# Node-table lookup on TensorE: operand precision, SBUF placement of the table, marks and codes, and the waits around them

A Trainium2 kernel in raw Bass, reviewed for correctness before it was run.

## The reference

~~~python
import numpy as np
import jax
import jax.numpy as jnp
def _softmax(x, axis=-1):
    return jax.nn.softmax(x, axis=axis)
def _gelu(x):
    return jax.nn.gelu(x, approximate=True)
def _silu(x):
    return jax.nn.silu(x)
def _sigmoid(x):
    return jax.nn.sigmoid(x)
def _layernorm(x, axis=-1, eps=1e-05):
    m = jnp.mean(x, axis=axis, keepdims=True)
    v = jnp.var(x, axis=axis, keepdims=True)
    return (x - m) / jnp.sqrt(v + eps)
def _scatter_add(tgt, idx, src, axis=0):
    return tgt.at[idx].add(src)
def _segment_sum(src, seg, n):
    return jax.ops.segment_sum(src, seg, n)
kernel_name = 'mk_gnn_ffn_d1_gnn_r8_c4d39d'
def setup_inputs(seed: int=0):
    np.random.seed(seed)
    _w = jnp.asarray
    def _rec_inputs():
        import jax
        import jax.numpy as jnp
        _gk = jax.random.key(seed)
        x = -0.0003713 + 1 * jax.random.normal(jax.random.fold_in(_gk, 1), (6250, 256), jnp.float32)
        _s = jax.random.randint(jax.random.fold_in(_gk, 2), (100000,), 0, 6250, jnp.int32)
        _d = jax.random.randint(jax.random.fold_in(_gk, 3), (100000,), 0, 6250, jnp.int32)
        _loop = jnp.arange(6250, dtype=jnp.int32)
        src = jnp.concatenate([_s, _d, _loop])
        dst = jnp.concatenate([_d, _s, _loop])
        _o = jnp.argsort(dst, stable=True)
        src = src[_o]
        dst = dst[_o]
        return (x, src, dst)
    x, src, dst = _rec_inputs()
    def _L0_gnn_setup():
        import jax, jax.numpy as jnp
        import numpy as np
        N = 6250
        E = 100000
        H = 8
        CPH = 16
        IN = 256
        OUT = 256
        NEG = 0.2
        EPS = 1e-05
        def _gat_conv(x, W, att_src, att_dst, bias, src, dst):
            xw = (x @ W).reshape(N, H, CPH)
            a_s = jnp.einsum('nhc,hc->nh', xw, att_src)
            a_d = jnp.einsum('nhc,hc->nh', xw, att_dst)
            loop = jnp.arange(N)
            src = jnp.concatenate([src, loop])
            dst = jnp.concatenate([dst, loop])
            e = jax.nn.leaky_relu(a_s[src] + a_d[dst], NEG)
            m = jax.ops.segment_max(e, dst, num_segments=N)
            p = jnp.exp(e - m[dst])
            s = jax.ops.segment_sum(p, dst, num_segments=N)
            alpha = p / s[dst]
            out = jax.ops.segment_sum(xw[src] * alpha[:, :, None], dst, num_segments=N)
            return out.reshape(N, H * CPH) + bias
        key = jax.random.key(seed)
        ks = jax.random.split(key, 12)
        x = jax.random.normal(ks[0], (N, IN), dtype=jnp.float32)
        row = jax.random.randint(ks[1], (E,), 0, N)
        off = jax.random.randint(ks[2], (E,), 1, N)
        col = (row + off) % N
        edge_index = jnp.stack([row, col], axis=0).astype(jnp.int64)
        g = 1.0 / np.sqrt(IN)
        def gat_params(k):
            k1, k2, k3 = jax.random.split(k, 3)
            W = jax.random.normal(k1, (IN, H * CPH), dtype=jnp.float32) * g
            a_s = jax.random.normal(k2, (H, CPH), dtype=jnp.float32) * 0.1
            a_d = jax.random.normal(k3, (H, CPH), dtype=jnp.float32) * 0.1
            b = jnp.zeros((H * CPH,), dtype=jnp.float32)
            return (W, a_s, a_d, b)
        W0, as0, ad0, b0 = gat_params(ks[3])
        W1, as1, ad1, b1 = gat_params(ks[4])
        gamma = jnp.ones((OUT,), dtype=jnp.float32)
        beta = jnp.zeros((OUT,), dtype=jnp.float32)
        return {'x': x, 'edge_index': edge_index, 'W0': W0, 'as0': as0, 'ad0': ad0, 'b0': b0, 'W1': W1, 'as1': as1, 'ad1': ad1, 'b1': b1, 'gamma': gamma, 'beta': beta}
    _L0_gnn_all = _L0_gnn_setup()
    _L0_gnn_in = {k: v for k, v in _L0_gnn_all.items() if k in ('W0', 'as0', 'ad0', 'b0', 'W1', 'as1', 'ad1', 'b1', 'gamma', 'beta')}
    del _L0_gnn_all
    def _L0_ffn_setup():
        import jax, jax.numpy as jnp
        import numpy as np
        TOP_K = 2
        key = jax.random.key(seed)
        ks = jax.random.split(key, 4)
        B, L, D, H, E = (8, 512, 256, 1024, 8)
        s = 0.02
        return {'x': jax.random.normal(ks[0], (B, L, D), jnp.float32), 'Wg': jax.random.normal(ks[1], (D, E), jnp.float32) * s, 'bg': jnp.zeros((E,), jnp.float32), 'W1': jax.random.normal(ks[2], (E, D, H), jnp.float32) * s, 'b1': jnp.zeros((E, H), jnp.float32), 'W2': jax.random.normal(ks[3], (E, H, D), jnp.float32) * s, 'b2': jnp.zeros((E, D), jnp.float32)}
    _L0_ffn_all = _L0_ffn_setup()
    _L0_ffn_in = {k: v for k, v in _L0_ffn_all.items() if k in ('Wg', 'bg', 'W1', 'b1', 'W2', 'b2')}
    del _L0_ffn_all
    return {'x': x, 'src': src, 'dst': dst, 'L0_gnn_W0': _L0_gnn_in['W0'], 'L0_gnn_as0': _L0_gnn_in['as0'], 'L0_gnn_ad0': _L0_gnn_in['ad0'], 'L0_gnn_b0': _L0_gnn_in['b0'], 'L0_gnn_W1': _L0_gnn_in['W1'], 'L0_gnn_as1': _L0_gnn_in['as1'], 'L0_gnn_ad1': _L0_gnn_in['ad1'], 'L0_gnn_b1': _L0_gnn_in['b1'], 'L0_gnn_gamma': _L0_gnn_in['gamma'], 'L0_gnn_beta': _L0_gnn_in['beta'], 'L0_ffn_Wg': _L0_ffn_in['Wg'], 'L0_ffn_bg': _L0_ffn_in['bg'], 'L0_ffn_W1': _L0_ffn_in['W1'], 'L0_ffn_b1': _L0_ffn_in['b1'], 'L0_ffn_W2': _L0_ffn_in['W2'], 'L0_ffn_b2': _L0_ffn_in['b2']}
def reference(x, src, dst, L0_gnn_W0, L0_gnn_as0, L0_gnn_ad0, L0_gnn_b0, L0_gnn_W1, L0_gnn_as1, L0_gnn_ad1, L0_gnn_b1, L0_gnn_gamma, L0_gnn_beta, L0_ffn_Wg, L0_ffn_bg, L0_ffn_W1, L0_ffn_b1, L0_ffn_W2, L0_ffn_b2):
    import jax
    import jax.numpy as jnp
    def _L0_gnn_ref(x, edge_index, W0, as0, ad0, b0, W1, as1, ad1, b1, gamma, beta):
        import jax, jax.numpy as jnp
        import numpy as np
        N = 6250
        E = 100000
        H = 8
        CPH = 16
        IN = 256
        OUT = 256
        NEG = 0.2
        EPS = 1e-05
        def _gat_conv(x, W, att_src, att_dst, bias, src, dst):
            xw = (x @ W).reshape(N, H, CPH)
            a_s = jnp.einsum('nhc,hc->nh', xw, att_src)
            a_d = jnp.einsum('nhc,hc->nh', xw, att_dst)
            loop = jnp.arange(N)
            src = jnp.concatenate([src, loop])
            dst = jnp.concatenate([dst, loop])
            e = jax.nn.leaky_relu(a_s[src] + a_d[dst], NEG)
            m = jax.ops.segment_max(e, dst, num_segments=N)
            p = jnp.exp(e - m[dst])
            s = jax.ops.segment_sum(p, dst, num_segments=N)
            alpha = p / s[dst]
            out = jax.ops.segment_sum(xw[src] * alpha[:, :, None], dst, num_segments=N)
            return out.reshape(N, H * CPH) + bias
        row, col = (edge_index[0], edge_index[1])
        h0 = _gat_conv(x, W0, as0, ad0, b0, row, col)
        nr, nc = (row[col], col[col])
        loop = jnp.arange(N)
        nr = jnp.concatenate([nr, loop])
        nc = jnp.concatenate([nc, loop])
        h1 = _gat_conv(x, W1, as1, ad1, b1, nr, nc)
        out = jnp.concatenate([h0, h1], axis=-1)
        out = out + x
        mu = out.mean(-1, keepdims=True)
        var = out.var(-1, keepdims=True)
        return (out - mu) / jnp.sqrt(var + EPS) * gamma + beta
    def _L0_ffn_ref(x, Wg, bg, W1, b1, W2, b2):
        import jax, jax.numpy as jnp
        import numpy as np
        TOP_K = 2
        B, L, D = x.shape
        E = W1.shape[0]
        xf = x.reshape(-1, D)
        gate_logits = xf @ Wg + bg
        top_w, top_i = jax.lax.top_k(gate_logits, TOP_K)
        top_w = jax.nn.softmax(top_w, axis=-1)
        w_dense = jnp.sum(jax.nn.one_hot(top_i, E, dtype=xf.dtype) * top_w[..., None], axis=1)
        out = jnp.zeros_like(xf)
        for e in range(E):
            h = jax.nn.gelu(xf @ W1[e] + b1[e], approximate=False)
            out = out + w_dense[:, e:e + 1] * (h @ W2[e] + b2[e])
        return out.reshape(B, L, D)
    edge_index = jnp.stack([src, dst])
    x = x + _L0_gnn_ref(_layernorm(x, axis=-1), edge_index, L0_gnn_W0, L0_gnn_as0, L0_gnn_ad0, L0_gnn_b0, L0_gnn_W1, L0_gnn_as1, L0_gnn_ad1, L0_gnn_b1, L0_gnn_gamma, L0_gnn_beta)
    x = x + _L0_ffn_ref(_layernorm(x, axis=-1)[None], L0_ffn_Wg, L0_ffn_bg, L0_ffn_W1, L0_ffn_b1, L0_ffn_W2, L0_ffn_b2)[0]
    return x
_drawn_inputs = setup_inputs
def setup_inputs(seed=0):
    import zlib
    import numpy as np
    out = dict(_drawn_inputs(seed))
    spreads = {'L0_gnn_b0': (0.0, 0.1),
     'L0_gnn_b1': (0.0, 0.1),
     'L0_gnn_gamma': (1.0, 0.2),
     'L0_gnn_beta': (0.0, 0.1),
     'L0_ffn_bg': (0.0, 0.301),
     'L0_ffn_b1': (0.0, 0.575),
     'L0_ffn_b2': (0.0, 0.1)}
    factors = {'L0_gnn_ad0': 5.261, 'L0_gnn_as1': 8.0, 'L0_gnn_ad1': 8.0}
    for name, (base, spread) in spreads.items():
        noise = np.random.default_rng([zlib.crc32(name.encode()), seed]).standard_normal(out[name].shape)
        drawn = base * np.exp(spread * noise) if base else spread * noise
        out[name] = jnp.asarray(drawn.astype(out[name].dtype))
    for name, factor in factors.items():
        out[name] = (out[name] * factor).astype(out[name].dtype)
    return out
~~~

## The kernel before

This version passed the check below.

Parts that the change does not touch are left out, as marked.

~~~python
from contextlib import ExitStack
import numpy as np
import concourse.bass as bass
from concourse import mybir
F32 = mybir.dt.float32
I32 = mybir.dt.int32
ALU = mybir.AluOpType
ACT = mybir.ActivationFunctionType
AX = mybir.AxisListType
P = 128
N = 6250
D = 256
NT = -(-N // P)
NP = NT * P
TAIL = N - (NT - 1) * P
E = 206250
HD = 8
CH = 16
F = HD * CH
C = -(-(E - NP) // P)
EP = NP + C * P
J = 31
ZJ = 62
ZT = EP // P
NB = -(-C // J)
CL = C - (NB - 1) * J
NS = 3
L = J + 1
HL = 8 * L
ENT = 9
J1 = NP // P
ROWT = F + HD
ROWS = F + 2 * HD
BLK = 275
NBLK = E // BLK
BIG = 1e30
NEX = 8
HID = 1024
KD = D // P
MH = HID // P
SLOTS = (2 * N + NEX * (P - 1)) // P
SKIP = 1 << 20
EPS = 1e-5
RB = 4
WR = 2 * ROWT + 4 * HD
GRP = 7
NG = NT // GRP
CO = (7, 14, 14, 14)
AT = (0, 7, 21, 35)
NA = len(CO)
WA = max(CO) + 1
TO = NS * J * ROWS
XO = TO + ROWS * L
REG = NP + P
ROWP = D + 4
AW = 38048
FIX = 5
BIASED_IN = ((0, 2), (0, 2), (1, 2), (1, 2), (2, 1), (3, 2), (3, 2))
OWN_ORDER = ((1, 0), (1, 1), (1, 2), (1, 3), (1, 4), (0, 0), (0, 1), (0, 2), (1, 5), (0, 3), (1, 6), (0, 4), (0, 5), (0, 6))
NOWN = 3
MAGIC = 12582912.0
SBUF_TOP = 229344
ROOM = 9088
CODES_AT = 8704
AHEAD = 2 * GRP
PEEL = 8
ZROW = 2
ZFIRST = 14
PEC = 3
PARTS = 2
PE0, PE1 = 10, NB - 1
TABLE_AT = 5
SPLIT_AT = 8
NPC = PEC * (PE1 - PE0)
LEV = 17
TPL = 3
MIDDLE = float(LEV * P // 2)
UPPER_BITS = -(1 << 12)
SPLITS = (((0, 13), (13, 12)), ((25, 12), (37, 12)))
LEVEL_ORDER = (0, LEV - 1, *range(1, LEV - 1))
STRETCHES = ((0, 5), (5, 9), (9, 13), (13, 17))
FIX_B = 7
assert SLOTS % 2 == 1 and FIX_B + 1 < PE0 - 1
assert NBLK * BLK == E and NG * GRP == NT and (NB + NA) % NS == 1 and sum(CO) == J1 and max(CO) * 2 * ROWS <= J * ROWS
assert CL + 1 <= WA and PEC < CL and 2 * HD * WA <= HL and 2 * ROWS * WA <= ROWS * L and ZT % ZJ == 0 and ZT * P == EP
def bc(ap, shape):
    return ap.to_broadcast(shape)
def build(nc, x, src, dst, W0, as0, ad0, b0, W1, as1, ad1, b1, gamma, beta, Wg, bg, eW1, eb1, eW2, eb2, out):
    ctx = ExitStack()
    with ctx:
        def sb(name, shape, dt=F32):
            return ctx.enter_context(nc.sbuf_tensor(name, shape, dt))
        def sem(name):
            return ctx.enter_context(nc.semaphore(name))
        def dram(name, shape, dt=F32):
            return nc.dram_tensor(name, shape, dt, kind="Internal").ap()
# ... lines 97 to 99 left out
        adt = dram("adt", [NP, 2 * HD])
        srcp = dram("srcp", [P, C], I32)
        adstart = dram("adstart", [EP, 2 * HD])
        state = [dram("state0", [EP, ROWS]), dram("state1", [NP, ROWS])]
        degd = dram("degd", [NP, 1])
        hbd = dram("hbd", [NG, P, GRP * D])
        placed = dram("placed", [NEX * REG + P + 2 * P, ROWP])
        xkept = dram("xkept", [NG, P, GRP * D])
        code_type = mybir.dt.float16
        codes = dram("codes", [NPC, P], code_type)
        states0 = state[0][NP:EP, :].rearrange("(p j) r -> p (j r)", p=P)
        states_a = [a[0:NP, :].rearrange("(p j) r -> p (j r)", p=P) for a in state]
        adstart_all = adstart.rearrange("(p j) r -> p (j r)", p=P)
        adstart_a = adstart[0:NP, :].rearrange("(p j) h -> p (j h)", p=P)
        adstart_c = adstart[NP:EP, :].rearrange("(p j) r -> p (j r)", p=P)
        room_at = -(-(SBUF_TOP - nc.sbuf_bytes_remaining) // 32) * 32
        room = sb("room", [P, ROOM])
        arena_at = -(-(SBUF_TOP - nc.sbuf_bytes_remaining) // 32) * 32
        AR = sb("AR", [P, AW])
        G = [AR[:, s * J * ROWS:(s + 1) * J * ROWS].rearrange("p (j r) -> p j r", r=ROWS) for s in range(NS)]
        pair_rows = [AR[:, s * J * ROWS:s * J * ROWS + max(CO) * 2 * ROWT].rearrange("p (j r) -> p j r", r=2 * ROWT) for s in range(NS)]
        def pair_states(s, n, k):
            return AR[:, s * J * ROWS + k * n * ROWS:s * J * ROWS + (k + 1) * n * ROWS]
        T2 = AR[:, TO:TO + ROWS * L]
        TS = T2.rearrange("p (f l) -> p f l", l=L)
        X = AR[:, XO:XO + NT * D].rearrange("p (t d) -> p t d", d=D)
        FB = XO + NT * D
        rounded = mybir.dt.float32r
        part_size = NT * ROWT
        table_parts = nc.alloc_sbuf_tensor_at("table_parts", [P, PARTS, part_size], rounded, offset=arena_at + 4 * XO, align_bytes=4)
        onehot = nc.alloc_sbuf_tensor_at("onehot", [P, LEV, PEC * P], rounded, offset=room_at, align_bytes=4)
        at = FB + PARTS * part_size - NT * D
        column_codes = [a.bitcast(code_type) for a in (AR[:, at:at + PEC * P // 2], room[:, CODES_AT:CODES_AT + PEC * P // 2])]
        assert at + PEC * P // 2 <= FB + 1152 and LEV * PEC * P <= CODES_AT and CODES_AT + PEC * P // 2 <= ROOM and LEV * TPL >= NT
        zero = room[:, 0:1024]
        ident = sb("ident", [P, P])
        ones = sb("ones", [P, P])
        shf = sb("shf", [P, P])
        wrap = sb("wrap", [P, P])
        tri = sb("tri", [P, P])
        pidx = sb("pidx", [P, 1])
        pcol = sb("pcol", [P, 1])
        aside = sb("aside", [P, 2])
        nid = sb("nid", [P, NT])
        nidh = sb("nidh", [P, NT])
        e8 = sb("e8", [P, HD])
# ... lines 146 to 206 left out
        ps = [ctx.enter_context(nc.psum_tensor(f"ps{i}", [P, 512], F32)) for i in range(8)]
# ... lines 208 to 241 left out
        chunk_adst_gathered = [sem("chunk_adst_gathered_b"), sem("chunk_adst_gathered_a")]
        degrees_moved_then_table_loaded = sem("degrees_moved_then_table_loaded")
        idx_loaded = [sem(f"idx_loaded{s}") for s in range(NS)]
        adst_loaded = [sem(f"adst_loaded{s}") for s in range(NS)]
        adst_turned = sem("adst_turned")
        batch_gathered = [sem(f"batch_gathered{s}") for s in range(NS)]
        batch_stored = [sem(f"batch_stored{s}") for s in range(NS)]
        weight_diffs_ready = sem("weight_diffs_ready")
        decay_diffs_ready = sem("decay_diffs_ready")
        weights_ready = sem("weights_ready")
        decays_ready = sem("decays_ready")
        entry_used = sem("entry_used")
        searched_by_act = sem("searched_by_act")
        codes_loaded = [sem(f"codes_loaded{s}") for s in range(2)]
        levels_used = sem("levels_used")
        columns_taken = sem("columns_taken")
        parts_ready = sem("parts_ready")
        rows_copied = sem("rows_copied")
        cleared_then_node_half = sem("cleared_then_node_half")
        links_then_codes_ready = sem("links_then_codes_ready")
        last_states_spread = sem("last_states_spread")
        lasts_then_degrees_turned = sem("lasts_then_degrees_turned")
        chunks_turned = sem("chunks_turned")
        carry_diffs_ready = sem("carry_diffs_ready")
        carry_exps_ready = sem("carry_exps_ready")
        carries_summed = sem("carries_summed")
        carries_turned = sem("carries_turned")
        fix_rows_gathered = sem("fix_rows_gathered")
        fix_diffs_ready = sem("fix_diffs_ready")
# ... lines 271 to 353 left out
        V = nc.vector
        KO = 2 * J * ROWS
# ... lines 356 to 359 left out
        HB = NBLK // 2
        HJ = NBLK // 2 + 1
# ... lines 362 to 381 left out
        AI = [a.rearrange("p (h l) -> p h l", l=L) for a in AI2]
        same = cut(5820, C)
        column_banks = (ps[1], ps[5], ps[6])
        VIEW = {}
        for w, heads in ((L, HD), (WA, HD), (WA, 2 * HD)):
            n = heads * w
            flat = {"Z": cut(1152, n), "W": cut(1152 + HL, n), "R": cut(1152 + 2 * HL, n), "M": ps[2][:, 0:n], "N": ps[2][:, HL:HL + n], "E": ps[3][:, 0:n],
                    "RM": ps[3][:, HL:HL + n], "WP": ps[7][:, 0:n], "T": T2[:, 0:(heads // HD) * ROWS * w], "A0": cut(4880, n), "A1": cut(4880 + HL, n), "A2": cut(4880 + 2 * HL, n)}
            VIEW[w, heads] = {k: (a, a.rearrange("p (h l) -> p h l", l=w)) for k, a in flat.items()}
        eb2_flat = eb2b.rearrange("p e d -> p (e d)")
        own_pair_flat = own_pair.rearrange("p s t r -> p (s t r)")
        scores_flat = scores.rearrange("p t h -> p (t h)")
        degree_rows = share_of.rearrange("p a b c t h -> p (a b c t h)")[0:NT, 0:P]
        staging = room[:, 0:part_size]
        def repeats(w):
            return 512 // (HD * w)
        def feature_scans(w):
            return CH // repeats(w)
        def decays(w, k=0):
            return ps[4 + k][:, 0:repeats(w) * HD * w]
        def scans(q):
            return q * ENT
        def by_channel(a):
            return a.rearrange("p (c h) -> p h c", h=HD)
        def natural(a):
            return a.rearrange("p (h c) -> p h c", h=HD)
        assert 1152 + 3 * HL <= 1920 and 1920 + NS * J * 2 * HD <= 3408 and 4880 + NS * HL <= 5820 and 5820 + C <= AW - FB
        blk = AR[0:1, FB + 5832:FB + 5832 + NBLK]
        blk_raw = AR[0:1, FB + 5832 + NBLK:FB + 5832 + 2 * NBLK].bitcast(I32)
        assert 5832 + 2 * NBLK <= 5820 + C
# ... lines 412 to 430 left out
        LINK = (1, 1, 0)
        REP = (1, 0, 0)
        FIX_COLUMN = (1, 2, 0)
        FIX_STATE = (1, 0, 0)
        assert 3552 + 4 * F <= 4064
        GD = GRP * D
# ... lines 437 to 465 left out
        UP_AFTER = ((2, 0), (3, 2), (4, 3), (5, 4))
# ... lines 467 to 472 left out
        def _(sp):
            with nc.allow_non_contiguous_dma(reason="small tables, once"):
# ... lines 475 to 509 left out
                sp.wait_ge(starts_then_degrees_ready, NG + 1)
                sp.dma_start(degd.rearrange("(t p) a -> t (p a)", p=P), degree_rows).then_inc(degrees_moved_then_table_loaded, 16)
                sp.wait_ge(degrees_moved_then_table_loaded, 16)
                sp.dma_start(deg1[:, :], degd.rearrange("(p j) a -> p (j a)", p=P)).then_inc(degrees_moved_then_table_loaded, 16)
                sp.wait_ge(adst_scattered, 16 * NT)
                def load_piece_adst(q):
# ... lines 516 to 527 left out
                def fetch_codes(b):
                    if b == PE0:
                        sp.wait_ge(lists_stored, 32)
                        sp.wait_ge(x_rows_stored, 16 * NG)
                        sp.wait_ge(biased_stored, 16 * NG)
                    n = PEC * (b - PE0) * P
                    sp.dma_start(column_codes[b % 2], flat_codes[n:n + PEC * P].partition_broadcast(P)).then_inc(codes_loaded[b % 2], 16)
                def fetch_and_store(b):
                    sp.wait_ge(rows_copied, NA + b + 1)
# ... lines 537 to 558 left out
                def own(i):
                    k, g = OWN_ORDER[i]
                    if i >= NOWN:
                        was, h = OWN_ORDER[i - NOWN]
                        sp.wait_ge((conv_sum_ready, conv2_half_ready)[was], h + 1)
                    sp.dma_start(own_rows[i % NOWN], tab[k][g * GRP * P:(g + 1) * GRP * P, :].rearrange("(t p) r -> p t r", p=P)).then_inc(own_loaded[i % NOWN], 16)
                for b in range(NB):
                    if 1 <= b < PEEL:
                        g = b - 1
                        sp.wait_ge(biased_ready, 2 * (g + 1))
                        sp.dma_start(hbd[g], norm_again.rearrange("p t d -> p (t d)")).then_inc(biased_stored, 16)
                        sp.dma_start(xkept[g], X[:, g * GRP:(g + 1) * GRP, :].rearrange("p t d -> p (t d)")).then_inc(x_rows_stored, 16)
                    if b == TABLE_AT:
                        sp.wait_ge(x_rows_stored, 16 * TABLE_AT)
                        sp.wait_ge(adstart_cleared, 16 * (ZT // ZJ))
                        sp.wait_ge(zeros_then_pads_stored, 16)
                        sp.wait_ge(adst_stored, 16)
                        for q in range(RB):
                            sp.wait_ge(row_stored[q], 16 * (-(-(NT - q) // RB)))
                        sp.wait_ge(degrees_moved_then_table_loaded, 32)
                        sp.dma_start(staging.rearrange("p (t r) -> p t r", r=ROWT), tab[0].rearrange("(t p) r -> p t r", p=P)).then_inc(degrees_moved_then_table_loaded, 16)
                    if b == FIX + 1:
                        sp.wait_ge(links_then_codes_ready, 3)
                        sp.dma_start(codes.rearrange("c p -> p c"), code_out).then_inc(lists_stored, 16)
                    if b == NB - 1:
                        sp.wait_ge(levels_used, len(STRETCHES) * (PE1 - PE0))
                        for i in range(NOWN):
                            own(i)
                        sp.wait_ge(batch_stored[1], stored_count(1))
                        for g in range(2):
                            biased(g)
                    fetch_and_store(b)
                sp.wait_ge(batch_stored[2], stored_count(2))
# ... lines 592 to 610 left out
                for g in range(NG):
# ... lines 612 to 621 left out
                    if g >= 1:
                        sp.wait_ge(x_rows_stored, 16 * (NG + g))
                    sp.dma_start(out[g * GRP * P:(g + 1) * GRP * P, :].rearrange("(t p) d -> p t d", p=P), X[:, g * GRP:(g + 1) * GRP, :]).then_inc(x_rows_stored, 16)
                    for e, h in UP_AFTER:
                        if g == h:
# ... lines 627 to 635 left out
                sp.dma_start(placed[NEX * REG:NEX * REG + P, :], padrow[:, :]).then_inc(zeros_then_pads_stored, 16)
                sp.wait_ge(x_rows_stored, 32 * NG)
                for i in range(3):
                    sp.wait_ge(tokens_placed[i], 16 * 2 * GRP * (2 if i + 4 < NG - 1 else 1))
# ... lines 640 to 665 left out
        def _(pool):
# ... lines 667 to 760 left out
            def last_states2(n, a=0, z=GRP):
                if n >= 4 and a == 0:
                    pool.wait_ge(conv2_half_ready, n - 3)
                for t in range(a, z):
                    pool.indirect_dma_start(out=states2[n % 4][:, t, :], out_offset=None, in_=state[1],
                                            in_offset=bass.IndirectOffsetOnAxis(ap=node_index[:, 3, n * GRP + t:n * GRP + t + 1], axis=0)).then_inc(states2_gathered[n % 4], 16)
            pool.wait_ge(biased_stored, 16 * NG)
            pool.wait_ge(zeros_then_pads_stored, 16)
            pool.wait_ge(fix_rows_stored, 32)
            pool.wait_ge(levels_used, len(STRETCHES) * (PE1 - PE0))
            for n in range(4):
                last_states2(n)
# ... lines 773 to 812 left out
        def _(act):
            S = nc.scalar
# ... lines 815 to 833 left out
            def within(t):
                act.wait_ge(block_gathered[t % AHEAD], 16 * (t // AHEAD + 1))
                S.activation(blkrow[t % AHEAD], blkrow[t % AHEAD].bitcast(I32), ACT.Sign, bias=nidh[:, t:t + 1], scale=-1.0, accum_out=node_count[:, 1, t:t + 1]).then_inc(block_counted, 1)
            def search_signs(t):
                k = sum(act_searches(q) for q in range(t))
                if k >= len(sign_junk):
                    act.wait_ge(searched_by_act, k - len(sign_junk) + 1)
                S.activation(sign_junk[k % len(sign_junk)], firsts, ACT.Sign, bias=nidh[:, t:t + 1], scale=-1.0, accum_out=node_count[:, 0, t:t + 1]).then_inc(searched_by_act, 1)
            act.wait_ge(cleared_then_node_half, 2)
            act.wait_ge(block_firsts_ready, 3)
# ... lines 844 to 866 left out
            def turn_adst(b, w=L):
# ... lines 868 to 870 left out
                if b == 0:
                    act.wait_ge(chunk_adst_gathered[0], 16)
                    S.copy(to[:, :, 1], chunk_adst[:, 0, 0:HD])
                    first = 1
                S.copy(to[:, :, 1 + first:n + 1], adst_in[:, s, first:n, 0, :].rearrange("p j h -> p h j")).then_inc(adst_turned, 1)
            def turn_piece_adst(q):
                s, n = q % NS, CO[q]
                act.wait_ge(adst_loaded[s], 16 * (q // NS + 1))
                to, first = VIEW[WA, 2 * HD][f"A{s}"][1], 0
                if q == 0:
                    act.wait_ge(chunk_adst_gathered[1], 16)
                    S.copy(to[:, :, 1], chunk_adst[:, 1, :])
                    first = 1
                S.copy(to[:, :, 1 + first:n + 1], adst_in[:, s, first:n].rearrange("p j k h -> p (k h) j")).then_inc(adst_turned, 1)
            def piece_weights(q):
                n = CO[q]
                W, WP, TS = (VIEW[WA, 2 * HD][k][1] for k in ("W", "WP", "T"))
# ... lines 888 to 900 left out
            def copy_piece_back(q):
                n, TS = CO[q], VIEW[WA, 2 * HD]["T"][1]
                for k in range(2):
# ... lines 904 to 906 left out
                    last = S.copy(rows_out[:, :, F:ROWS], TS[:, k * ROWS + F:(k + 1) * ROWS, 1:n + 1].rearrange("p f j -> p j f"))
                last.then_inc(rows_copied, 1)
            def batch_weights(b, w=L):
                q, n = NA + b, cols(b)
                W, WP, TS = (VIEW[w, HD][k][1] for k in ("W", "WP", "T"))
# ... lines 912 to 923 left out
            def copy_back(b, w=L):
                q, s, n = NA + b, slot(b), cols(b)
                TS = VIEW[w, HD]["T"][1]
# ... lines 927 to 932 left out
            def normalise_again(g):
                if g >= 1:
                    act.wait_ge(biased_stored, 16 * g)
                for t in range(GRP):
                    n = g * GRP + t
                    last = S.activation(norm_again[:, t, :], X[:, n, :], ACT.Identity, bias=nmr[:, n:n + 1], scale=rstd[:, n:n + 1])
                last.then_inc(norm_again_ready, 1)
            act.wait_ge(cleared_then_node_half, 3)
            turn_piece_adst(0)
            for q in range(NA):
                piece_weights(q)
                if q + 1 < NA:
                    turn_piece_adst(q + 1)
                else:
                    turn_adst(0)
                piece_decays(q)
                copy_piece_back(q)
            def mark_stretch(b, i):
                n, (first, end) = b - PE0, STRETCHES[i]
                if i == 0:
                    act.wait_ge(parts_ready, len(SPLITS))
                    act.wait_ge(codes_loaded[b % 2], 16 * (n // 2 + 1))
                if n >= 1:
                    act.wait_ge(levels_used, len(STRETCHES) * (n - 1) + i + 1)
                for a in range(first, end):
                    v = LEVEL_ORDER[a]
                    last = S.activation(onehot[:, a, :], column_codes[b % 2], ACT.Abs, bias=minus_code[:, v:v + 1])
                last.then_inc(marked_by_act, 1)
                count = 2 * (len(STRETCHES) * n + i) + 1
                act.wait_ge(marked_by_act, count)
                S.activation(onehot[:, first:end, :], onehot[:, first:end, :], ACT.Relu, bias=1.0, scale=-1.0).then_inc(marked_by_act, 1)
            def whole_batch(b, w=L, next_w=L):
                if 1 <= b < PEEL:
# ... lines 966 to 998 left out
            for g in range(NG):
                deviations(g, 0)
                for t in range(GRP):
                    last = S.activation(halves[g][:, t, :], halves[g][:, t, :], ACT.Identity, bias=group_scale[:, 2, t:t + 1], scale=group_scale[:, 1, t:t + 1])
                last.then_inc(group_normalised, 1)
                if g >= 1:
                    act.wait_ge(gate_diff_ready, g)
# ... lines 1006 to 1019 left out
                for t in range(0, GRP, 2):
                    for q in range(t, min(t + 2, GRP)):
                        last = row_of(q)
                    last.then_inc(first_rows_ready, 1)
                    if t >= 2:
                        turned_copy(t - 2)
# ... lines 1026 to 1028 left out
            def gelu(i, s):
# ... lines 1030 to 1032 left out
                for h in range(2):
                    act.wait_ge(hidden_half_ready, i * 4 + (2 * s + h + 1))
                    for m in range(h * MH // 2, (h + 1) * MH // 2):
                        last = S.activation(hsT[s][:, m, :], ps[2 * s + h][:, (m % 4) * P:(m % 4 + 1) * P], ACT.Gelu, bias=bcur[:, s, m:m + 1])
                last.then_inc(gelu_ready, 1)
            for s in range(2):
                gelu(0, s)
# ... lines 1040 to 1044 left out
        def _(pe):
            T = nc.tensor
            pe.wait_ge(constants_made, 2)
            pe.wait_ge(block_firsts_ready, 1)
            for q in range(2):
                mm = T.matmul(ps[6 + q][:, 0:HB], ones[0:1, :], blk[:, q * HB:(q + 1) * HB], start=True, stop=True)
            mm.then_inc(block_firsts_ready, 1)
            def project(t):
                pe.wait_ge(norm_turned_copied, t + 1)
# ... lines 1054 to 1057 left out
                for k in range(KD):
                    mm = T.matmul(ps[2 + t % 2][:, 0:WR], hT[:, t % 2, k * P:(k + 1) * P], Wc[:, k, :], start=(k == 0), stop=(k == KD - 1))
                mm.then_inc(projected, 1)
            def shift_counts(g):
                pe.wait_ge(counts_ready, g + 1)
# ... lines 1063 to 1066 left out
            for t in range(NT):
                pe.wait_ge(norm_ready, t + 1)
                if t >= 2:
                    pe.wait_ge(norm_turned_copied, t - 1)
                for k in range(KD):
                    mm = T.transpose(ps[t % 2][:, k * P:(k + 1) * P], hrow[:, t % 2, k * P:(k + 1) * P], ident[:, :])
                mm.then_inc(norm_turned, 1)
                if t >= 1:
                    project(t - 1)
                for n in range(NG):
                    if t == count_step(n) + 1:
                        shift_counts(n)
            project(NT - 1)
            def product(bank, mark, a, k):
                v = LEVEL_ORDER[a]
                w = TPL * ROWT
                z = min(w, NT * ROWT - v * w)
                return T.matmul(bank[:, 0:z], mark, table_parts[:, k, v * w:v * w + z], start=(a == 0 and k == 0), stop=(a == LEV - 1 and k == PARTS - 1))
            def columns(b, i):
                n, (first, end) = b - PE0, STRETCHES[i]
                if i == 0 and n >= 1:
                    pe.wait_ge(columns_taken, n)
                pe.wait_ge(marked_by_act, 2 * (len(STRETCHES) * n + i + 1))
                for a in range(first, end):
                    for c in range(PEC):
                        for k in range(PARTS):
                            mm = product(column_banks[c], onehot[:, a, c * P:(c + 1) * P], a, k)
                mm.then_inc(levels_used, 1)
            pe.wait_ge(edge_lists_used, 1)
            T.matmul(ps[1][:, 0:2], shf[:, :], ends[:, 0:2], start=True, stop=False)
            T.matmul(ps[1][:, 0:1], wrap[:, :], ends[:, 1:2], start=False, stop=True).then_inc(lasts_then_degrees_turned, 1)
            pe.wait_ge(starts_then_degrees_ready, NG)
            T.transpose(ps[6][0:NT, 0:P], node_count[:, 4, :], ident[:, :]).then_inc(lasts_then_degrees_turned, 1)
            def chain(n):
                pe.wait_ge(last_states_spread, n + 1)
                pe.wait_ge(links_then_codes_ready, 1)
                if n >= 1:
                    pe.wait_ge(fix_rows_ready, n)
                lk, k = sml[:, 8 + LINK[n]:9 + LINK[n]], REP[n]
                T.matmul(ps[0][:, 0:P], bc(lk, [P, P]), ident[:, :], start=True, stop=True)
                T.matmul(ps[0][:, P:2 * P], rep[:, k, 1, :], ident[:, :], start=True, stop=True)
                T.matmul(ps[0][:, 2 * P:3 * P], rep[:, k, 0, :], ident[:, :], start=True, stop=True)
                T.matmul(ps[0][:, 3 * P:4 * P], lasts[n][:, 0:F], ident[:, :], start=True, stop=True).then_inc(chunks_turned, 1)
                pe.wait_ge(carries_summed, n + 1)
                for q in range(3):
                    mm = T.transpose(ps[1][:, q * P:(q + 1) * P], chunk_run[:, q, 0:P], ident[:, :])
                mm.then_inc(carries_turned, 1)
            for n in range(2):
                chain(n)
            pe.wait_ge(parts_ready, len(SPLITS))
            for b in range(PE0, PE1):
                for i in range(len(STRETCHES)):
                    columns(b, i)
            chain(2)
            def ranks(g):
                pe.wait_ge(mask_ready, g + 1)
                mk = route_of[:, 3, :, :].rearrange("p t e -> p (t e)")
                T.matmul(ps[7][:, 0:GRP * NEX], tri[:, :], mk, start=True, stop=False)
                for d in range(1, GRP):
                    T.matmul(ps[7][:, d * NEX:GRP * NEX], ones[:, :], mk[:, 0:(GRP - d) * NEX], start=False, stop=False)
                T.matmul(ps[7][:, 0:GRP * NEX], ones[:, :], bc(mask_sum[:, g, :].unsqueeze(1), [P, GRP, NEX]), start=False, stop=False)
                T.matmul(ps[7][:, 0:GRP * NEX], ones[0:1, :], bc(e8r[0:1, :].unsqueeze(1), [1, GRP, NEX]), start=False, stop=True).then_inc(ranks_ready, 1)
# ... lines 1129 to 1136 left out
            for g in range(NG):
                if g >= 1:
                    ranks(g - 1)
                for t in range(0, GRP, 2):
                    w = min(2, GRP - t)
                    pe.wait_ge(first_rows_ready, g * 4 + t // 2 + 1)
                    for q in range(w):
                        for k in range(KD):
                            mm = T.transpose(ps[(t // 2) % 2][:, (q * KD + k) * P:(q * KD + k + 1) * P], pr[g % 4][:, t + q, k * P:(k + 1) * P], ident[:, :])
                    mm.then_inc(tokens_turned, 1)
                    if t >= 2:
                        logits(g, t - 2)
# ... lines 1149 to 1152 left out
            def turn(s):
                for k in range(KD):
                    mm = T.transpose(ps[4][:, k * P:(k + 1) * P], xs[:, s, k * P:(k + 1) * P], ident[:, :])
                mm.then_inc(tile_turned, 1)
            def up(s, t):
                for h in range(2):
                    pe.wait_ge(w1_half_ready, t * 2 + (h + 1))
                    for m in range(MH // 2):
                        for k in range(KD):
                            mm = T.matmul(ps[2 * s + h][:, m * P:(m + 1) * P], w1_cur[:, k, (h * 4 + m) * P:(h * 4 + m + 1) * P], xsT[:, s, k, :],
                                          start=(k == 0), stop=(k == KD - 1))
                    mm.then_inc(hidden_half_ready, 1)
            def down(s, e):
                for m in range(MH):
                    mm = T.matmul(ps[5][:, 0:D], hsT[s][:, m, :], AR[:, bass.ds(e * (MH * D) + (NEX * KD * HID + m * D), D)],
                                  start=(m == 0), stop=(m == MH - 1))
                mm.then_inc(answer_product_ready, 1)
            pe.wait_ge(pads_then_tiles_ready, 2)
            pe.wait_ge(tile_loaded[0], 16)
# ... lines 1172 to 1198 left out
        def _(dve):
# ... lines 1200 to 1301 left out
            for k, to in enumerate((F, 2 * F + HD)):
                last = V.tensor_tensor(Wc[:, :, 2 * ROWT + (2 + k) * HD:2 * ROWT + (3 + k) * HD], Wc[:, :, to:to + HD],
                                       Wc[:, :, 2 * ROWT + k * HD:2 * ROWT + (k + 1) * HD], ALU.add)
            last.then_inc(att_weights_ready, 1)
            for t in range(GRP):
                gather_stats(t)
# ... lines 1308 to 1352 left out
            def scan_piece(p, more):
# ... lines 1354 to 1356 left out
                WP, T, TS = view["WP"][1], view["T"][0], view["T"][1]
# ... lines 1358 to 1370 left out
                dd()
                V.tensor_tensor(W[:, :, js], Z[:, :, js], RM[:, :, js], ALU.subtract).then_inc(weight_diffs_ready, 1)
                if p >= 1:
                    dve.wait_ge(rows_copied, p)
# ... lines 1375 to 1392 left out
                for k in range(2):
                    dve.wait_ge(decays_ready, 2 * p + k + 1)
                    a = (k * ROWS + F) * WA
                    last = V.tensor_tensor_scan(T[:, a:a + HD * WA], decays(WA, k)[:, 0:HD * WA], T[:, a:a + HD * WA], 0.0, ALU.mult, ALU.add)
                last.then_inc(entry_used, 1)
                step = repeats(WA) * HD * WA
                for k in range(2):
# ... lines 1400 to 1411 left out
            def scan_batch(b, w=L, next_w=L):
# ... lines 1413 to 1423 left out
                dd()
                V.tensor_tensor(W[:, :, js], Z[:, :, js], RM[:, :, js], ALU.subtract).then_inc(weight_diffs_ready, 1)
                dve.wait_ge(rows_copied, q)
                if w != L:
# ... lines 1428 to 1456 left out
            V.memset(R2, -BIG)
            dve.wait_ge(degrees_moved_then_table_loaded, 32)
            V.tensor_scalar(dneg[:, :], deg1[:, :], 0.0, -BIG, ALU.is_equal, ALU.mult)
            dd()
# ... lines 1461 to 1492 left out
            def take_columns(b):
                dve.wait_ge(batch_stored[slot(b)], free_count(b))
                dve.wait_ge(levels_used, len(STRETCHES) * (b - PE0 + 1))
                for q in range(TPL):
                    for c in range(PEC):
                        to = G[slot(b)][:, cols(b) - PEC + c, 0:ROWT]
                        n = PEC * (b - PE0) + c
                        pick, of = tile_pick[:, n, q:q + 1], column_banks[c][:, q * ROWT:(q + 1) * ROWT]
                        if q == 0:
                            last = V.tensor_scalar(to, of, pick, None, ALU.mult)
                        else:
                            last = V.scalar_tensor_tensor(to, of, pick, to, ALU.mult, ALU.add)
                    if q == TPL - 1:
                        last.then_inc(columns_taken, 1)
                    dd()
            def split_table(k):
                if k == 0:
                    dve.wait_ge(degrees_moved_then_table_loaded, 48)
                    dve.wait_ge(x_rows_stored, 16 * NG)
                    dve.wait_ge(biased_stored, 16 * NG)
                for first, n in SPLITS[k]:
                    a, z = first * ROWT, (first + n) * ROWT
                    upper = room[:, part_size:part_size + n * ROWT]
                    V.tensor_scalar(upper.bitcast(I32), staging[:, a:z].bitcast(I32), UPPER_BITS, None, ALU.bitwise_and)
                    dd()
                    V.tensor_copy(table_parts[:, 0, a:z], upper)
                    last = V.tensor_tensor(table_parts[:, 1, a:z], staging[:, a:z], upper, ALU.subtract)
                    dd()
                last.then_inc(parts_ready, 1)
            def whole_batch(b, w=L, next_w=L):
                if SPLIT_AT <= b < SPLIT_AT + len(SPLITS):
                    split_table(b - SPLIT_AT)
                if by_pe(b):
                    take_columns(b)
                marks(NA + b, cols(b), same[:, b * J:b * J + cols(b)], VIEW[w, HD], VIEW[next_w, HD] if b + 1 < NB else None)
                dve.wait_ge(batch_gathered[slot(b)], gather_count(b))
                scan_batch(b, w, next_w)
            whole_batch(0)
            fin_ = scr[:, 64:64 + 4 * NT].rearrange("p (k t) -> p k t", k=4)
            for k in range(2):
                top_ = float(EP if k == 0 else N)
                V.tensor_scalar(fin_[:, 0, :], node_count[:, 2, :], top_, None, ALU.min)
                V.tensor_scalar(fin_[:, 1, :], node_count[:, 3, :], top_, None, ALU.min)
                dd()
                V.tensor_tensor(fin_[:, 2, :], fin_[:, 0, :], fin_[:, 1, :], ALU.is_gt)
                V.scalar_tensor_tensor(fin_[:, 3, :], fin_[:, 0, :], -1.0, nid[:, :], ALU.add, ALU.subtract)
                dd()
                V.tensor_tensor(fin_[:, 3, :], fin_[:, 3, :], fin_[:, 2, :], ALU.mult)
# ... lines 1541 to 1590 left out
            def fix_maxima(n):
# ... lines 1592 to 1596 left out
                V.tensor_tensor(fix_diff[:, 0, :], fix_row[:, ROWT:ROWS], fix_max, ALU.subtract)
                V.tensor_tensor(fix_diff[:, 1, :], run_m, fix_max, ALU.subtract).then_inc(fix_diffs_ready, 1)
            def fix_sums(n):
                dve.wait_ge(fix_exps_ready, n + 1)
# ... lines 1601 to 1663 left out
            def shares(k, g):
# ... lines 1665 to 1677 left out
                V.tensor_tensor(z[:, 0], z[:, 0], z[:, 2], ALU.subtract)
                V.tensor_tensor(z[:, 1], zk, z[:, 2], ALU.subtract).then_inc(share_diffs_ready[k], 1)
            def combine(k, g):
                z = share_of[:, k, g % 2]
# ... lines 1682 to 1711 left out
            def choose(g):
# ... lines 1713 to 1718 left out
                for t in range(GRP):
                    V.max_index(tix[:, t, :], top[:, t, :], route_of[:, 0, t, :])
                V.tensor_tensor(gate_w[:, 0, :], top[:, :, 1], top[:, :, 0], ALU.subtract).then_inc(gate_diff_ready, 1)
                dd()
                V.tensor_copy(pos[:, :, :], tix[:, :, 0:2].rearrange("p t k -> p k t"))
# ... lines 1724 to 1733 left out
            def settle(g):
# ... lines 1735 to 1739 left out
                if g == NG - 1:
                    last.then_inc(totals_masked, 1)
                V.reciprocal(gate_w[:, 1, :], gate_w[:, 1, :])
                dd()
# ... lines 1744 to 1910 left out
_INS = ["x", "src", "dst", "L0_gnn_W0", "L0_gnn_as0", "L0_gnn_ad0", "L0_gnn_b0", "L0_gnn_W1", "L0_gnn_as1", "L0_gnn_ad1",
        "L0_gnn_b1", "L0_gnn_gamma", "L0_gnn_beta", "L0_ffn_Wg", "L0_ffn_bg", "L0_ffn_W1", "L0_ffn_b1", "L0_ffn_W2", "L0_ffn_b2"]
def kernel(**inputs):
# ... lines 1914 to 1917 left out
    for name in _INS:
        a = np.ascontiguousarray(inputs[name])
        arrays[f"in_{name}"] = a
        args.append(nc.dram_tensor(f"in_{name}", a.shape, mybir.dt.from_np(a.dtype), kind="ExternalInput").ap())
    args.append(nc.dram_tensor("out_0", (NP + P, D), F32, kind="ExternalOutput").ap())
# ... lines 1923 to 1926 left out
~~~

## The change

The matrix-product row lookup stops splitting the node table into two rounded parts and multiplies the fp32 table once by fp32 one-hot marks. The table is loaded straight into the part of the arena that held `X`, once those rows are saved in `xkept`. One code buffer moves to the last columns of `X`. The VectorE split and its semaphore go away, and ScalarE and TensorE wait on the table load instead, which halves the lookup matmuls and frees VectorE work.

~~~diff
--- before.py
+++ after.py
@@ -58,26 +58,21 @@
 BIASED_IN = ((0, 2), (0, 2), (1, 2), (1, 2), (2, 1), (3, 2), (3, 2))
 OWN_ORDER = ((1, 0), (1, 1), (1, 2), (1, 3), (1, 4), (0, 0), (0, 1), (0, 2), (1, 5), (0, 3), (1, 6), (0, 4), (0, 5), (0, 6))
 NOWN = 3
 MAGIC = 12582912.0
-SBUF_TOP = 229344
 ROOM = 9088
 CODES_AT = 8704
 AHEAD = 2 * GRP
 PEEL = 8
 ZROW = 2
 ZFIRST = 14
 PEC = 3
-PARTS = 2
 PE0, PE1 = 10, NB - 1
 TABLE_AT = 5
-SPLIT_AT = 8
 NPC = PEC * (PE1 - PE0)
 LEV = 17
 TPL = 3
 MIDDLE = float(LEV * P // 2)
-UPPER_BITS = -(1 << 12)
-SPLITS = (((0, 13), (13, 12)), ((25, 12), (37, 12)))
 LEVEL_ORDER = (0, LEV - 1, *range(1, LEV - 1))
 STRETCHES = ((0, 5), (5, 9), (9, 13), (13, 17))
 FIX_B = 7
 assert SLOTS % 2 == 1 and FIX_B + 1 < PE0 - 1
@@ -111,11 +106,9 @@
         states_a = [a[0:NP, :].rearrange("(p j) r -> p (j r)", p=P) for a in state]
         adstart_all = adstart.rearrange("(p j) r -> p (j r)", p=P)
         adstart_a = adstart[0:NP, :].rearrange("(p j) h -> p (j h)", p=P)
         adstart_c = adstart[NP:EP, :].rearrange("(p j) r -> p (j r)", p=P)
-        room_at = -(-(SBUF_TOP - nc.sbuf_bytes_remaining) // 32) * 32
         room = sb("room", [P, ROOM])
-        arena_at = -(-(SBUF_TOP - nc.sbuf_bytes_remaining) // 32) * 32
         AR = sb("AR", [P, AW])
         G = [AR[:, s * J * ROWS:(s + 1) * J * ROWS].rearrange("p (j r) -> p j r", r=ROWS) for s in range(NS)]
         pair_rows = [AR[:, s * J * ROWS:s * J * ROWS + max(CO) * 2 * ROWT].rearrange("p (j r) -> p j r", r=2 * ROWT) for s in range(NS)]
         def pair_states(s, n, k):
@@ -123,15 +116,14 @@
         T2 = AR[:, TO:TO + ROWS * L]
         TS = T2.rearrange("p (f l) -> p f l", l=L)
         X = AR[:, XO:XO + NT * D].rearrange("p (t d) -> p t d", d=D)
         FB = XO + NT * D
-        rounded = mybir.dt.float32r
         part_size = NT * ROWT
-        table_parts = nc.alloc_sbuf_tensor_at("table_parts", [P, PARTS, part_size], rounded, offset=arena_at + 4 * XO, align_bytes=4)
-        onehot = nc.alloc_sbuf_tensor_at("onehot", [P, LEV, PEC * P], rounded, offset=room_at, align_bytes=4)
-        at = FB + PARTS * part_size - NT * D
+        table = AR[:, XO:XO + part_size]
+        onehot = room[:, 0:LEV * PEC * P].rearrange("p (a e) -> p a e", a=LEV)
+        at = XO + NT * D - PEC * P // 2
         column_codes = [a.bitcast(code_type) for a in (AR[:, at:at + PEC * P // 2], room[:, CODES_AT:CODES_AT + PEC * P // 2])]
-        assert at + PEC * P // 2 <= FB + 1152 and LEV * PEC * P <= CODES_AT and CODES_AT + PEC * P // 2 <= ROOM and LEV * TPL >= NT
+        assert XO + part_size <= at and LEV * PEC * P <= CODES_AT and CODES_AT + PEC * P // 2 <= ROOM and LEV * TPL >= NT
         zero = room[:, 0:1024]
         ident = sb("ident", [P, P])
         ones = sb("ones", [P, P])
         shf = sb("shf", [P, P])
@@ -254,9 +246,8 @@
         searched_by_act = sem("searched_by_act")
         codes_loaded = [sem(f"codes_loaded{s}") for s in range(2)]
         levels_used = sem("levels_used")
         columns_taken = sem("columns_taken")
-        parts_ready = sem("parts_ready")
         rows_copied = sem("rows_copied")
         cleared_then_node_half = sem("cleared_then_node_half")
         links_then_codes_ready = sem("links_then_codes_ready")
         last_states_spread = sem("last_states_spread")
@@ -391,9 +382,8 @@
         eb2_flat = eb2b.rearrange("p e d -> p (e d)")
         own_pair_flat = own_pair.rearrange("p s t r -> p (s t r)")
         scores_flat = scores.rearrange("p t h -> p (t h)")
         degree_rows = share_of.rearrange("p a b c t h -> p (a b c t h)")[0:NT, 0:P]
-        staging = room[:, 0:part_size]
         def repeats(w):
             return 512 // (HD * w)
         def feature_scans(w):
             return CH // repeats(w)
@@ -575,9 +565,9 @@
                         sp.wait_ge(adst_stored, 16)
                         for q in range(RB):
                             sp.wait_ge(row_stored[q], 16 * (-(-(NT - q) // RB)))
                         sp.wait_ge(degrees_moved_then_table_loaded, 32)
-                        sp.dma_start(staging.rearrange("p (t r) -> p t r", r=ROWT), tab[0].rearrange("(t p) r -> p t r", p=P)).then_inc(degrees_moved_then_table_loaded, 16)
+                        sp.dma_start(table.rearrange("p (t r) -> p t r", r=ROWT), tab[0].rearrange("(t p) r -> p t r", p=P)).then_inc(degrees_moved_then_table_loaded, 16)
                     if b == FIX + 1:
                         sp.wait_ge(links_then_codes_ready, 3)
                         sp.dma_start(codes.rearrange("c p -> p c"), code_out).then_inc(lists_stored, 16)
                     if b == NB - 1:
@@ -949,9 +939,10 @@
                 copy_piece_back(q)
             def mark_stretch(b, i):
                 n, (first, end) = b - PE0, STRETCHES[i]
                 if i == 0:
-                    act.wait_ge(parts_ready, len(SPLITS))
+                    act.wait_ge(degrees_moved_then_table_loaded, 48)
+                    act.wait_ge(x_rows_stored, 16 * NG)
                     act.wait_ge(codes_loaded[b % 2], 16 * (n // 2 + 1))
                 if n >= 1:
                     act.wait_ge(levels_used, len(STRETCHES) * (n - 1) + i + 1)
                 for a in range(first, end):
@@ -1076,22 +1067,21 @@
                 for n in range(NG):
                     if t == count_step(n) + 1:
                         shift_counts(n)
             project(NT - 1)
-            def product(bank, mark, a, k):
+            def product(bank, mark, a):
                 v = LEVEL_ORDER[a]
                 w = TPL * ROWT
                 z = min(w, NT * ROWT - v * w)
-                return T.matmul(bank[:, 0:z], mark, table_parts[:, k, v * w:v * w + z], start=(a == 0 and k == 0), stop=(a == LEV - 1 and k == PARTS - 1))
+                return T.matmul(bank[:, 0:z], mark, table[:, v * w:v * w + z], start=(a == 0), stop=(a == LEV - 1))
             def columns(b, i):
                 n, (first, end) = b - PE0, STRETCHES[i]
                 if i == 0 and n >= 1:
                     pe.wait_ge(columns_taken, n)
                 pe.wait_ge(marked_by_act, 2 * (len(STRETCHES) * n + i + 1))
                 for a in range(first, end):
                     for c in range(PEC):
-                        for k in range(PARTS):
-                            mm = product(column_banks[c], onehot[:, a, c * P:(c + 1) * P], a, k)
+                        mm = product(column_banks[c], onehot[:, a, c * P:(c + 1) * P], a)
                 mm.then_inc(levels_used, 1)
             pe.wait_ge(edge_lists_used, 1)
             T.matmul(ps[1][:, 0:2], shf[:, :], ends[:, 0:2], start=True, stop=False)
             T.matmul(ps[1][:, 0:1], wrap[:, :], ends[:, 1:2], start=False, stop=True).then_inc(lasts_then_degrees_turned, 1)
@@ -1112,9 +1102,9 @@
                     mm = T.transpose(ps[1][:, q * P:(q + 1) * P], chunk_run[:, q, 0:P], ident[:, :])
                 mm.then_inc(carries_turned, 1)
             for n in range(2):
                 chain(n)
-            pe.wait_ge(parts_ready, len(SPLITS))
+            pe.wait_ge(degrees_moved_then_table_loaded, 48)
             for b in range(PE0, PE1):
                 for i in range(len(STRETCHES)):
                     columns(b, i)
             chain(2)
@@ -1504,25 +1494,9 @@
                             last = V.scalar_tensor_tensor(to, of, pick, to, ALU.mult, ALU.add)
                     if q == TPL - 1:
                         last.then_inc(columns_taken, 1)
                     dd()
-            def split_table(k):
-                if k == 0:
-                    dve.wait_ge(degrees_moved_then_table_loaded, 48)
-                    dve.wait_ge(x_rows_stored, 16 * NG)
-                    dve.wait_ge(biased_stored, 16 * NG)
-                for first, n in SPLITS[k]:
-                    a, z = first * ROWT, (first + n) * ROWT
-                    upper = room[:, part_size:part_size + n * ROWT]
-                    V.tensor_scalar(upper.bitcast(I32), staging[:, a:z].bitcast(I32), UPPER_BITS, None, ALU.bitwise_and)
-                    dd()
-                    V.tensor_copy(table_parts[:, 0, a:z], upper)
-                    last = V.tensor_tensor(table_parts[:, 1, a:z], staging[:, a:z], upper, ALU.subtract)
-                    dd()
-                last.then_inc(parts_ready, 1)
             def whole_batch(b, w=L, next_w=L):
-                if SPLIT_AT <= b < SPLIT_AT + len(SPLITS):
-                    split_table(b - SPLIT_AT)
                 if by_pe(b):
                     take_columns(b)
                 marks(NA + b, cols(b), same[:, b * J:b * J + cols(b)], VIEW[w, HD], VIEW[next_w, HD] if b + 1 < NB else None)
                 dve.wait_ge(batch_gathered[slot(b)], gather_count(b))
~~~

## The check

The check is the build for the chip, then a run in the instruction-level simulator with its race detector on. The run must end, and the outputs must be finite and agree with the reference within bounds. The ways it can end:

A. it passes
B. a data race: two accesses to the same memory (SBUF, PSUM or DRAM) that nothing orders, a PSUM bank conflict among them
C. a semaphore race: a wait that different increments can meet, or an increment or clear that is not ordered with a wait and can change what the wait sees
D. deadlock or hang: instructions wait on each other for ever, whether the build finds the cycle, the simulator stops, or the run times out
E. NaN or inf turns up in an output or on the way
F. wrong values: finite, but they differ from the reference by more than the check allows
G. a read of memory that was never written or still holds another tile's data, or an access out of bounds
H. the build refuses the kernel: no space, an operand or instruction that the hardware rules do not allow, or a check of the builder such as low-precision accumulation
I. the chip stops the program with an error

## The review, before the run

**Table over `X`: early overwrite.** This is the first risk, because the load is issued at `b == TABLE_AT` (5), before `X` is fully saved.
- `part_size` is 49·136 = 6664 columns, and an `X` group is 7·256 = 1792. The table therefore ends in tile 26, inside group 3.
- At trip 5, SP has already issued the store for `g = 4` and then waits `x_rows_stored >= 80`. Exactly five stores are out, so 80 means groups 0..4 have landed; no later store can fill the count.
- Each store follows `biased_ready >= 2*(g+1)`, which should put the ScalarE read in `normalise_again` and the biasing before it.
- Groups 4..6 are tiles 28..48, so work still pending there does not touch the table.

**Code buffer at the end of `X`.** `at` is XO+12352, 64 words inside tile 48, and the table ends at XO+6664. The first `fetch_codes` waits for `x_rows_stored` 112 and `biased_stored` 112. Safe.

**Reuse afterwards.** The old parts covered XO..XO+13328, a superset of the new table and this code buffer. Reloads still wait for `levels_used >= 4*40` on SP and Pool.

**`room`.** The marks use 17·384 = 6528 columns, inside the old staging range. The zero-source reads finish before SP issues the table load, and ScalarE waits for 48 on that load before its first mark. The odd code buffer at 8704..8896 is unchanged.

**Semaphores.**
- `degrees_moved_then_table_loaded` gets three serial DMAs (16, 32, 48). SP waits for 32 before issuing the third, so 48 means the table landed.
- ScalarE's `x_rows_stored >= 112` is met by the seven saves only. The output stores come after SP's `levels_used` wait, hence after every mark.
- `levels_used` still rises four times per batch, and `mm` is the last product of each stretch.
- No new wait depends on a later action of its own engine, so no cycle appears.

**Lost VectorE ordering.** VectorE no longer waits for the saves at batch 8. By `take_columns(10)` it regains that order through codes, marks, `levels_used`. Its visible work in batches 8 and 9 does not touch `X`.

**PSUM, the least trusted place.** `parts_ready >= 2` also placed the first `columns` product after VectorE had reached batch 9. `chain(1)` leaves transposes in `ps[1]`, which is also `column_banks[0]`, and `columns(10, 0)` waits for no reader of them directly.
- The order must now come through `marked_by_act`: ScalarE follows VectorE's `weight_diffs_ready` batch by batch.
- `FIX_B + 1 < PE0 - 1` (8 < 9) keeps the second fix ahead of the batch where the first marks probably start. The ScalarE body is hidden, so this is probable rather than proved.
- `ps[5]` was last used by the pieces, well before. The `ps[6]` degree transpose is read before `degrees_moved_then_table_loaded` can rise.

**Accumulation.** Each bank starts at `a == 0` with 408 columns, under 512. Level 16 is 136 wide and ends at 6664. The three interleaved groups are in separate banks, so one start does not clear another's written bits (Trainium skill, "PSUM — Partial Sum Buffer").

**Numerics.** Marks are exactly 0 or 1, because the codes are small integers held exactly in fp16. One fp32 table row times a one-hot is at least as accurate as two rounded parts.

**Build.** Both operands are fp32, as in `project`. `rearrange` with `a=LEV` divides 6528 evenly. No visible use of a deleted name remains. Space does not grow, since the removed tensors were aliases.

Chances: A 82%, B 8%, C 1%, D 2%, E 1%, F 2%, G 1%, H 2%, I 1%.

Forecast: A

## The result

The version failed with a data race.

~~~text
PsumBankConflict: PSUM bank conflict (core 0): PE WRITE(ps1) and the earlier DVE READ(ps1) both use PSUM bank 1, partitions 0-31, and nothing orders them: the earlier instruction is DVE instruction #817 and engine PE is only synchronized with DVE instructions through #814. Two engines may not access one 2048-byte PSUM bank within the same 32-partition quadrant at the same time, reads included and whether or not their bytes overlap (here partitions 0-127 on DVE and 0-127 on PE): the bank is one single-ported RAM per partition and the hardware does not arbitrate. On trn2 the NEFF runs to completion and NRT reports TRAINIUM_NC_ERROR_TYPE_PSUM_COLLISION (NRT_EXEC_COMPLETED_WITH_ERR, code 1004), a colliding read can return corrupted data and a colliding Activation or DVE write is mostly dropped; measured for every pairing of a PE write, an Activation read or write and a DVE read or write in one block, clean across quadrants and across banks. Order the two with a semaphore wait, or put them on different banks. (neuron-cc's scheduler fences such pairs, in a pass concourse does not run; Tile serializes the accesses to each PSUM bank.)
Prior Instruction I-14361 : DVE TensorTensor out=[dt.float32@AR_set+30672:[[38048, 128], [1, 128]]] in=[dt.float32@ps1_set+256:[[512, 128], [1, 128]], dt.float32@AR_set+30560:[[38048, 128], [1, 8], [0, 16]]] op=AluOpType.mult 
Current Instruction I-9808 :  PE Matmult wait:S[marked_by_act]>=2 out=[dt.float32@ps1_set:[[512, 128], [1, 408]]] in=[dt.float32@AR_set+18000:[[38048, 128], [1, 408]], dt.float32@room_set:[[9088, 128], [1, 128]]] start_tensor_calc=True stop_tensor_calc=False tile_size=(128, 128) tile_position=(0, 0) 
~~~

## The repair

A later version passed the same check. Against the failing version:

~~~diff
--- before.py
+++ after.py
@@ -1098,18 +1098,19 @@
                 T.matmul(ps[0][:, 2 * P:3 * P], rep[:, k, 0, :], ident[:, :], start=True, stop=True)
                 T.matmul(ps[0][:, 3 * P:4 * P], lasts[n][:, 0:F], ident[:, :], start=True, stop=True).then_inc(chunks_turned, 1)
                 pe.wait_ge(carries_summed, n + 1)
                 for q in range(3):
                     mm = T.transpose(ps[1][:, q * P:(q + 1) * P], chunk_run[:, q, 0:P], ident[:, :])
                 mm.then_inc(carries_turned, 1)
             for n in range(2):
                 chain(n)
             pe.wait_ge(degrees_moved_then_table_loaded, 48)
+            pe.wait_ge(fix_rows_ready, 2)
             for b in range(PE0, PE1):
                 for i in range(len(STRETCHES)):
                     columns(b, i)
             chain(2)
             def ranks(g):
                 pe.wait_ge(mask_ready, g + 1)
                 mk = route_of[:, 3, :, :].rearrange("p t e -> p (t e)")
                 T.matmul(ps[7][:, 0:GRP * NEX], tri[:, :], mk, start=True, stop=False)
                 for d in range(1, GRP):
~~~

## Why

**The fault.** The change deleted the waits on `parts_ready`, which had kept TensorE from overwriting `ps[1]` before VectorE had finished with it.

`chain(n)` ends with three transposes into one bank, `T.transpose(ps[1][:, q * P:(q + 1) * P], chunk_run[:, q, 0:P], ident[:, :])`. VectorE then reads them. The same bank is the first of `column_banks = (ps[1], ps[5], ps[6])`, which the lookup products write.

`chain` protects itself against its predecessor: for `n >= 1` it waits `pe.wait_ge(fix_rows_ready, n)`. That covers the readers of `chain(0)` before `chain(1)`, and the readers of `chain(1)` before `chain(2)`. The column loop, however, stands between `chain(1)` and `chain(2)`, and it writes `ps[1]` with no such wait of its own.

Before the change, the gap was closed by `pe.wait_ge(parts_ready, len(SPLITS))`. VectorE raised `parts_ready` the second time from `split_table(1)`, at its batch 9. VectorE's second fix evidently came earlier in its stream, so a wait meant for the table also ordered the bank. ScalarE's first mark waited on the same semaphore.

Both waits were replaced by `degrees_moved_then_table_loaded >= 48`, a DMA completion. SP issues that load at trip 5, so it proves nothing about VectorE's later fix work. The other waits visible in `mark_stretch` ahead of the first mark, on `x_rows_stored` and `codes_loaded`, count DMAs too.

**The message.** The matmul waits for `marked_by_act>=2`. The wait is `2 * (len(STRETCHES) * n + i + 1)`, so n = 0 and i = 0: it is in `columns(10, 0)`. It reads AR+18000, which is XO (13392 + 4608), reads the marks at offset 0 of `room`, and writes 408 columns with start set. It is the first product into `ps[1]`.

The earlier access is a VectorE multiply that reads `ps1+256`, 128 wide: the block of the third transpose, q = 2. That read is DVE #817, and TensorE is known to follow VectorE only through #814. The matmul covers columns 0 to 407, so it shares both the bank and the very bytes.

**The repair.** One line does it: `pe.wait_ge(fix_rows_ready, 2)` before the column loop. It is the condition that `chain(2)` already waits for before it reuses the bank, repeated ahead of the column loop. It cures the race with a real semaphore order rather than hiding it. `columns` needs nothing more per trip, since `columns_taken` orders later batches.

The repair leaves the table's place in the arena, the fp32 operands, the moved code buffer and the ScalarE waits unchanged, and that version passed. The table's place, the fp32 operands and the moved code buffer did not cause the failure.

**Not settled.** The lines that raise `fix_rows_ready`, VectorE's readers of `ps[1]` and ScalarE's calls of `mark_stretch` are left out. That the read belongs to `chain(1)` is inferred from the wait on 1 before that chain and from the repair's count of 2. Which instruction #814 is, and whether other reads of `ps[1]` were equally exposed, the evidence does not show.

## On a chip

Yes, if the two accesses meet in time: the Trainium skill's page "PSUM — Partial Sum Buffer" says that a TensorE write against a VectorE read of one bank and quadrant raises `PSUM_COLLISION` (status 1004) and can corrupt the read. Even without a same-cycle collision, the matmul overwrites columns 256 to 383, so a late read would take lookup products instead of carries; this follows from the code and the tool message. No chip run is shown, so how often the timing would let it happen is unknown.

## The review in hindsight

The review found the place and named it least trusted: "`columns(10, 0)` waits for no reader of them directly." It also saw that `parts_ready` had carried the order. It then talked itself out of the fault with "The order must now come through `marked_by_act`: ScalarE follows VectorE's `weight_diffs_ready` batch by batch", and with `FIX_B + 1 < PE0 - 1`, ending at 82% for a pass and 8% for a race.

That step assumed where ScalarE's first marks run. That term of the assert compares batch numbers; it makes no engine wait. The visible waits in `mark_stretch` ahead of the first mark are DMA counts, and SP's trips up to 7 can meet `x_rows_stored`; no printed line shows that any of them proves that VectorE has read the second chain's transposes.

The code offered a direct test: `chain(2)` must wait for `fix_rows_ready >= 2` before it reuses `ps[1]`, and `columns` reuses the same bank earlier without it. With no printed line closing the gap, the suspicion should have decided the letter.

## What to carry to other kernels

When a change removes a stage and its semaphore, list everything the old wait ordered, including buffers that have nothing to do with its name. For each PSUM bank the waiting engine writes next, find the wait that covers the last reader on the other engine. A DMA completion that stands in for a compute engine's signal carries, of the compute engines' work, only the order that the DMA's issuer had seen when it issued the DMA, and an assert over batch numbers orders nothing.
